# A change to a kernel

A Trainium2 kernel in raw Bass. Each change is traced through the code before it is run; then its result is given, and at the end why.

## The inputs

From the reference program:

~~~python
kernel_name = 'mk_gnn_ffn_d1_gnn_r8_c4d39d'
~~~

The reference program's inputs, by name, type and shape:

~~~text
x: float32 [6250, 256]
src: int32 [206250]
dst: int32 [206250]
L0_gnn_W0: float32 [256, 128]
L0_gnn_as0: float32 [8, 16]
L0_gnn_ad0: float32 [8, 16]
L0_gnn_b0: float32 [128]
L0_gnn_W1: float32 [256, 128]
L0_gnn_as1: float32 [8, 16]
L0_gnn_ad1: float32 [8, 16]
L0_gnn_b1: float32 [128]
L0_gnn_gamma: float32 [256]
L0_gnn_beta: float32 [256]
L0_ffn_Wg: float32 [256, 8]
L0_ffn_bg: float32 [8]
L0_ffn_W1: float32 [8, 256, 1024]
L0_ffn_b1: float32 [8, 1024]
L0_ffn_W2: float32 [8, 1024, 256]
L0_ffn_b2: float32 [8, 256]
~~~

## The kernel

This version passes the check below. Parts that the changes do not touch are left out, as marked.

~~~python
from contextlib import ExitStack
import numpy as np
import concourse.bass as bass
from concourse import mybir
F32 = mybir.dt.float32
I32 = mybir.dt.int32
ALU = mybir.AluOpType
ACT = mybir.ActivationFunctionType
AX = mybir.AxisListType
P = 128
N = 6250
D = 256
NT = -(-N // P)
NP = NT * P
TAIL = N - (NT - 1) * P
E = 206250
HD = 8
CH = 16
# ... lines 19 to 27 stand in the diff
BLK = 275
NBLK = E // BLK
BIG = 1e30
NEX = 8
HID = 1024
KD = D // P
MH = HID // P
# ... lines 35 to 37 left out
RB = 4
# ... lines 39 to 55 stand in the diff
    ctx = ExitStack()
    with ctx:
        def sb(name, shape, dt=F32):
            return ctx.enter_context(nc.sbuf_tensor(name, shape, dt))
        def sem(name):
            return ctx.enter_context(nc.semaphore(name))
# ... lines 62 to 65 left out
        table_rows = tables.rearrange("k n r -> (k n) r")
        adt = dram("adt", [NP, 2 * HD])
        srcp = dram("srcp", [P, C], I32)
        adstart = dram("adstart", [EP, 2 * HD])
        state = [dram("state0", [EP, ROWS]), dram("state1", [NP, ROWS])]
        degd = dram("degd", [NP, 1])
        hbd = dram("hbd", [NP, D])
        placed = dram("placed", [NEX * REG + P, ROWP])
# ... lines 74 to 82 stand in the diff
        shf = sb("shf", [P, P])
# ... lines 84 to 99 left out
        nmr = sb("nmr", [P, NT])
        hT4 = sb("hT4", [P, 2, 2 * D])
        hT = hT4[:, :, 0:D]
# ... lines 103 to 109 stand in the diff
        deg1 = sb("deg1", [P, J1])
        dneg = sb("dneg", [P, J1])
        ifirst = sb("ifirst", [P, 1], I32)
        node_count = sb("node_count", [P, 8, NT])
        carry_tab = sb("carry_tab", [P, 2, ROWS])
        sml = sb("sml", [P, 16])
# ... lines 116 to 122 stand in the diff
        share_of = sb("share_of", [P, 2, 5, 2, GRP, HD])
# ... lines 124 to 139 left out
        ps = [ctx.enter_context(nc.psum_tensor(f"ps{i}", [P, 512], F32)) for i in range(8)]
        held = [sem(f"held{i}") for i in range(5)]
        constants_made = sem("constants_made")
# ... lines 143 to 151 left out
        biased_ready = sem("biased_ready")
        biased_stored = sem("biased_stored")
# ... lines 154 to 156 left out
        adstart_cleared = sem("adstart_cleared")
# ... lines 158 to 168 left out
        edge_lists_used = sem("edge_lists_used")
# ... lines 170 to 174 left out
        block_gathered = [sem(f"block_gathered{i}") for i in range(AHEAD)]
# ... lines 176 to 180 left out
        chunk_adst_gathered = sem("chunk_adst_gathered")
# ... lines 182 to 203 stand in the diff
        chunks_turned = sem("chunks_turned")
# ... lines 205 to 237 left out
        group_normalised = sem("group_normalised")
# ... lines 239 to 245 stand in the diff
        tile_loaded = [sem("tile_loaded_a"), sem("tile_loaded_b")]
# ... lines 247 to 254 left out
        def hold(eng, which, s, value):
            eng.wait_ge(s, value)
            if not isinstance(value, int):
                eng.sem_inc(held[which], 1)
        def at_tile(t):
            return slice(t, t + 1) if isinstance(t, int) else bass.ds(t, 1)
        def counted_at(t):
            return [b for b in (2 * t - 6, 2 * t - 5) if 0 <= b < NT]
        def count_step(g):
            return max(g * GRP // 2 + 8, g * GRP + 4)
# ... lines 265 to 274 stand in the diff
        scr = AR[:, FB:FB + 1024]
# ... lines 276 to 325 stand in the diff
        term_buf = AR[:, at:at + GRP * D].rearrange("p (t d) -> p t d", d=D)
        at += GRP * D
        prs.append(AR[:, at:at + 2 * GRP * ROWP].rearrange("p (k t r) -> p k t r", k=2, r=ROWP))
# ... lines 329 to 335 left out
        at = 2 * NEX * KD * HID
# ... lines 337 to 342 left out
        hsT = [a.rearrange("p (m t) -> p m t", m=MH) for a in (AR[:, at:at + HID], zero[:, :])]
        at += HID
        ys = AR[:, at:at + 2 * D].rearrange("p (s d) -> p s d", s=2)
# ... lines 346 to 352 stand in the diff
            with nc.allow_non_contiguous_dma(reason="small tables, once"):
                sp.dma_start(blk_raw, dst.rearrange("(a b) -> a b", b=BLK)[:, 0:1].rearrange("a b -> b a")).then_inc(block_firsts_loaded, 16)
# ... lines 355 to 359 left out
                sp.dma_start(X[0:TAIL, NT - 1, :], x[(NT - 1) * P:N, :]).then_inc(x_loaded[NG - 1], 16)
# ... lines 361 to 364 left out
                for a, z in ((0, 112), (112, P - 1)):
                    sp.dma_start(srcI[a:z, :], src[a * C:z * C].rearrange("(p j) -> p j", j=C)).then_inc(edges_loaded, 16)
                sp.dma_start(srcI[P - 1:P, 0:E - (P - 1) * C], src[(P - 1) * C:E].rearrange("(a j) -> a j", a=1)).then_inc(edges_loaded, 16)
                sp.dma_start(idx1[:, 0, :], src[0:NP].rearrange("(p j) -> p j", j=J1)).then_inc(edges_loaded, 16)
                sp.dma_start(idx1[:, 1, :], dst[0:NP].rearrange("(p j) -> p j", j=J1)).then_inc(edges_loaded, 16)
                sp.wait_ge(constants_made, 1)
                for t in range(NT):
                    sp.wait_ge(row_copied, t + 1)
                    sp.dma_start(tables[:, t * P:(t + 1) * P, :].rearrange("k p r -> p k r"),
                                 row[:, t % RB, 0:2 * ROWT].rearrange("p (k r) -> p k r", k=2)).then_inc(row_stored[t % RB], 16)
                    if t < NB:
                        sp.dma_start(adstart_c[:, t * J * 2 * HD:(t + 1) * J * 2 * HD], zero[:, 0:J * 2 * HD]).then_inc(adstart_cleared, 16)
                    if t == 4 * GRP:
                        sp.wait_ge(edges_loaded, 80)
                        sp.dma_start(srcp, srcI).then_inc(src_stored, 16)
                    if t == 5 * GRP:
                        sp.wait_ge(src_stored, 16)
                        sp.dma_start(idx[:, 0, :], srcp[:, 0:J]).then_inc(idx_loaded[0], 16)
                sp.wait_ge(row_kept, NT)
                sp.dma_start(adt.rearrange("(t p) h -> p t h", p=P), scores[:, :, 0:2 * HD]).then_inc(adst_stored, 16)
                sp.wait_ge(starts_ready, NG)
                sp.dma_start(degd.rearrange("(t p) a -> p (t a)", p=P), node_count[:, 4, :]).then_inc(degrees_stored, 16)
# ... lines 387 to 434 stand in the diff
                    sp.dma_start(w2s[:, e, :, :], eW2[e].rearrange("(m p) d -> p m d", p=P)).then_inc(expert_weights_loaded, 16)
                def biased(g):
                    sp.dma_start(norm_x, hbd[g * GRP * P:(g + 1) * GRP * P, :].rearrange("(t p) d -> p t d", p=P)).then_inc(biased_loaded, 16)
                own(0)
                biased(0)
                for g in range(NG):
                    if g + 1 < NG:
# ... lines 442 to 483 left out
        def _(pool):
# ... lines 485 to 504 left out
            def fetch_blocks(n):
                pool.wait_ge(block_found, n + 1)
                for t in range(n * GRP, (n + 1) * GRP):
                    if n >= 2:
                        pool.wait_ge(block_counted, t - AHEAD + 1)
                    pool.indirect_dma_start(out=blkrow[t % AHEAD].bitcast(I32), out_offset=None, in_=dblk,
                                            in_offset=bass.IndirectOffsetOnAxis(ap=node_index[:, 0, t:t + 1], axis=0)).then_inc(block_gathered[t % AHEAD], 16)
            def scatter_scores(n):
                pool.wait_ge(starts_ready, n + 1)
                pool.wait_ge(row_kept, (n + 1) * GRP)
                for t in range(n * GRP, (n + 1) * GRP):
                    pool.indirect_dma_start(out=adstart, out_offset=bass.IndirectOffsetOnAxis(ap=node_index[:, 1, t:t + 1], axis=0),
                                            in_=scores[:, t, 0:2 * HD], in_offset=None, bounds_check=EP - 1, oob_is_err=False).then_inc(adst_scattered, 16)
            for n in range(NG):
                fetch_blocks(n)
            pool.wait_ge(adstart_cleared, 16 * NB)
            for n in range(NG):
                scatter_scores(n)
            for q in range(RB):
                pool.wait_ge(row_stored[q], 16 * (-(-(NT - q) // RB)))
# ... lines 525 to 572 stand in the diff
                    for t in range(GRP):
                        pool.indirect_dma_start(out=placed, out_offset=bass.IndirectOffsetOnAxis(ap=ipos[:, n % 2, k, t:t + 1], axis=0),
                                                in_=pr[n % 2][:, k, t, :], in_offset=None, bounds_check=NEX * REG + P - 1, oob_is_err=False).then_inc(tokens_placed[n % 2], 16)
# ... lines 576 to 607 left out
        def _(act):
            S = nc.scalar
# ... lines 610 to 633 left out
            for t in range(NT + 2):
# ... lines 635 to 638 left out
                if 2 <= t < NT + 2:
# ... lines 640 to 659 stand in the diff
                for t in range(GRP):
# ... lines 661 to 676 stand in the diff
                    m = n % GRP
                    act.wait_ge(carry_picked, n + 1)
                    S.copy(node_carries[:, g % 2].rearrange("p k t r -> p (k t r)")[:, 2 * m * ROWS:2 * (m + 1) * ROWS], ps[4 + n % 2][:, 0:2 * ROWS]).then_inc(carry_copied, 1)
            def share_exps(g):
                act.wait_ge(share_diffs_ready, g + 1)
                S.activation(share_of[:, g % 2, 0:3, :, :, :], share_of[:, g % 2, 0:3, :, :, :], ACT.Exp).then_inc(share_exps_ready, 1)
            def deviations(g, q):
# ... lines 684 to 691 stand in the diff
# ... lines 692 to 696 left out
                for t in range(GRP):
                    last = S.activation(conv_sum[:, t, :], conv_sum[:, t, :], ACT.Identity, bias=group_scale[:, 2, t:t + 1], scale=group_scale[:, 1, t:t + 1])
# ... lines 699 to 709 left out
                for t in range(GRP):
                    last = row_of(0, t)
                last.then_inc(first_rows_ready, 1)
                for t in range(0, GRP, 2):
                    w = min(2, GRP - t)
                    for q in range(w):
                        last = row_of(1, t + q)
# ... lines 717 to 895 left out
        def _(dve):
            dd = dve.drain
            V.memset(X[:, NT - 1, :], 0.0).then_inc(last_rows_cleared, 1)
            V.memset(node_count[:, :, :], 0.0)
            V.memset(same[:, 0:1], 0.0)
            V.memset(same1[:, 0:1], 0.0)
            dve.wait_ge(block_firsts_loaded, 16)
# ... lines 903 to 910 stand in the diff
                V.bn_stats(ln[:, t, :], X[:, t, :])
# ... lines 912 to 980 left out
            for k, to in enumerate((F, 2 * F + HD)):
                last = V.tensor_tensor(Wc[:, :, 2 * ROWT + (2 + k) * HD:2 * ROWT + (3 + k) * HD], Wc[:, :, to:to + HD],
# ... lines 983 to 995 left out
            for t in range(NT + 3):
# ... lines 997 to 1016 left out
                if t == 4 * GRP:
# ... lines 1018 to 1081 stand in the diff
                cc = C if k == 0 else J1
# ... lines 1083 to 1102 left out
                V.tensor_scalar(bare[:, k, 1, :], fin_[:, 5, :], -1.0, BIG, ALU.add, ALU.mult)
                V.tensor_tensor(fin_[:, 5, :], fin_[:, 5, :], fin_[:, 4, :], ALU.mult)
# ... lines 1105 to 1110 stand in the diff
            dd()
            V.tensor_tensor(sml[:, 8:10], sml[:, 2:4], sml[:, 4:6], ALU.mult).then_inc(links_ready, 1)
            V.scalar_tensor_tensor(own_score[:, :, :], scores[:, :, 2 * HD:], 0.2, scores[:, :, 2 * HD:], ALU.mult, ALU.max)
            def carry_table(k, n):
# ... lines 1115 to 1139 left out
                V.memset(sml[:, 1:2], 0.0).then_inc(carries_summed, 1)
# ... lines 1141 to 1143 left out
                V.tensor_copy(carry_tab[:, k, ROWT:ROWS], ps[1][:, 0:P].rearrange("p (h c) -> p h c", h=HD)[:, :, 0])
                dd()
# ... lines 1146 to 1166 stand in the diff
                V.tensor_tensor(X[:, g * GRP:(g + 1) * GRP, :], X[:, g * GRP:(g + 1) * GRP, :], bc(beta_spread.unsqueeze(1), [P, GRP, D]), ALU.add)
            dve.wait_ge(params_loaded, 16 * (6 + NEX))
# ... lines 1169 to 1192 stand in the diff
                    V.bn_stats(group_stats[:, t, :], src_[:, t, :])
# ... lines 1194 to 1460 left out
~~~

## The check

Each version is built for the chip and then run in the instruction-level simulator with its race detector on. The run must end, and the outputs must be finite and agree with the reference within bounds. A version can fail by a data race, a semaphore race, a deadlock, NaN or inf, wrong values, a read of memory that it has not written, or a refusal by the build. The simulator fills memory that was never written with NaN and refuses most reads of bytes that still belong to an earlier tile.

## Change 1, to the kernel above

~~~diff
--- before.py
+++ after.py
@@ -19,9 +19,12 @@
 F = HD * CH
 C = -(-E // P)
 EP = C * P
-J = 62
+J = 31
 NB = C // J
-PARTS = ((0, 38), (38, J - 38))
+NS = 3
+L = J + 1
+HL = 8 * L
+ENT = 9
 J1 = NP // P
 ROWT = F + HD
 ROWS = F + 2 * HD
@@ -39,17 +42,20 @@
 WR = 2 * ROWT + 4 * HD
 GRP = 7
 NG = NT // GRP
-GW = 2 * J * ROWS
+CO = (J, NP // P - J)
+TO = NS * J * ROWS
+XO = TO + ROWS * L
 REG = NP + P
 ROWP = D + 2
-AW = 37904
+AW = 38048
 EARLY1 = 6
 EARLY = 4
 MAGIC = 12582912.0
 AHEAD = 2 * GRP
-PEEL = 8
+PEEL = 9
+BS = (NB + 2) // NS
 assert SLOTS % 2 == 1
-assert NB * J == C and NBLK * BLK == E and NG * GRP == NT and NB % 2 == 0 and J1 <= J
+assert NB * J == C and NBLK * BLK == E and NG * GRP == NT and NB % NS == 1 and sum(CO) == J1 and max(CO) <= J
 def bc(ap, shape):
     return ap.to_broadcast(shape)
 def build(nc, x, src, dst, W0, as0, ad0, b0, W1, as1, ad1, b1, gamma, beta, Wg, bg, eW1, eb1, eW2, eb2, out):
@@ -74,9 +80,11 @@
         states0 = state[0].rearrange("(p j) r -> p (j r)", p=P)
         adstart_c = adstart.rearrange("(p j) r -> p (j r)", p=P)
         AR = sb("AR", [P, AW])
-        G = [AR[:, s * J * ROWS:(s + 1) * J * ROWS].rearrange("p (j r) -> p j r", r=ROWS) for s in range(2)]
-        X = AR[:, GW:GW + NT * D].rearrange("p (t d) -> p t d", d=D)
-        FB = GW + NT * D
+        G = [AR[:, s * J * ROWS:(s + 1) * J * ROWS].rearrange("p (j r) -> p j r", r=ROWS) for s in range(NS)]
+        T2 = AR[:, TO:TO + ROWS * L]
+        TS = T2.rearrange("p (f l) -> p f l", l=L)
+        X = AR[:, XO:XO + NT * D].rearrange("p (t d) -> p t d", d=D)
+        FB = XO + NT * D
         zero = sb("zero", [P, 1024])
         ident = sb("ident", [P, P])
         ones = sb("ones", [P, P])
@@ -103,7 +111,7 @@
         scores = sb("scores", [P, NT, 4 * HD])
         same1 = sb("same1", [P, J1])
         ends = sb("ends", [P, 8])
-        idx = sb("idx", [P, 2, J], I32)
+        idx = sb("idx", [P, NS, J], I32)
         carry = sb("carry", [P, ROWS])
         idx1 = sb("idx1", [P, 2, J1], I32)
         dst1 = sb("dst1", [P, J1])
@@ -116,7 +124,6 @@
         bcur = sb("bcur", [P, 2, MH])
         hrow = sb("hrow", [P, 2, D])
         node_index = sb("node_index", [P, 4, NT], I32)
-        adst_carry = sb("adst_carry", [P, HD])
         chunk_adst = sb("chunk_adst", [P, 2, 2 * HD])
         ifirst1 = sb("ifirst1", [P, 1], I32)
         one_hot_of = sb("one_hot_of", [P, 2, 2 * P])
@@ -182,22 +189,18 @@
         degrees_stored = sem("degrees_stored")
         degrees_loaded = sem("degrees_loaded")
         conv2_gathered = sem("conv2_gathered")
-        last_part_gathered = sem("last_part_gathered")
-        conv2_weight_diffs_ready = sem("conv2_weight_diffs_ready")
-        conv2_decay_diffs_ready = sem("conv2_decay_diffs_ready")
-        conv2_weights_ready = sem("conv2_weights_ready")
-        conv2_decays_ready = sem("conv2_decays_ready")
-        conv2_states_ready = sem("conv2_states_ready")
-        conv2_stored = sem("conv2_stored")
-        idx_loaded = [sem("idx_loaded_a"), sem("idx_loaded_b")]
-        adst_loaded = [sem("adst_loaded_a"), sem("adst_loaded_b")]
-        batch_gathered = [sem("batch_gathered_a"), sem("batch_gathered_b")]
-        batch_stored = [sem("batch_stored_a"), sem("batch_stored_b")]
+        idx_loaded = [sem(f"idx_loaded{s}") for s in range(NS)]
+        adst_loaded = [sem(f"adst_loaded{s}") for s in range(NS)]
+        adst_turned = sem("adst_turned")
+        batch_gathered = [sem(f"batch_gathered{s}") for s in range(NS)]
+        batch_stored = [sem(f"batch_stored{s}") for s in range(NS)]
         weight_diffs_ready = sem("weight_diffs_ready")
         decay_diffs_ready = sem("decay_diffs_ready")
         weights_ready = sem("weights_ready")
         decays_ready = sem("decays_ready")
-        batch_done = sem("batch_done")
+        entry_used = sem("entry_used")
+        rows_copied = sem("rows_copied")
+        scan_cleared = sem("scan_cleared")
         links_ready = sem("links_ready")
         last_states_spread = sem("last_states_spread")
         lasts_shifted = sem("lasts_shifted")
@@ -239,7 +242,6 @@
         group_scales_ready = sem("group_scales_ready")
         row_ids_copied = sem("row_ids_copied")
         answer_added = sem("answer_added")
-        conv2_adst_loaded = sem("conv2_adst_loaded")
         first_rows_ready = sem("first_rows_ready")
         tokens_placed = [sem("tokens_placed_a"), sem("tokens_placed_b")]
         expert_weights_loaded = sem("expert_weights_loaded")
@@ -265,10 +267,11 @@
         def exists(t):
             return not isinstance(t, int) or t < SLOTS
         V = nc.vector
+        KO = 2 * J * ROWS
         srcI = AR[:, 0:C].bitcast(I32)
         dstI = AR[:, C:2 * C].bitcast(I32)
         dstF = AR[:, 2 * C:3 * C]
-        blkrow = [AR[:, J * ROWS + i * BLK:J * ROWS + (i + 1) * BLK] for i in range(AHEAD)]
+        blkrow = [AR[:, KO + i * BLK:KO + (i + 1) * BLK] for i in range(AHEAD)]
         HB = NBLK // 2
         HJ = NBLK // 2 + 1
         assert AHEAD * BLK <= 4000 and NBLK == 2 * HB and HB <= 512
@@ -276,50 +279,54 @@
         junk = [AR[:, FB + 1024 + HJ * m:FB + 1024 + HJ * (m + 1)].bitcast(mybir.dt.bfloat16)[:, 0:NBLK] for m in range(GRP)]
         firsts = AR[:, 3 * C:3 * C + NBLK]
         row = AR[:, FB + 1024 + GRP * HJ:FB + 1024 + GRP * HJ + RB * WR].rearrange("p (s r) -> p s r", s=RB)
-        assert 1024 + GRP * HJ + RB * WR <= 5788 and 3 * C + NBLK <= J * ROWS
+        assert 1024 + GRP * HJ + RB * WR <= 4880 and 3 * C + NBLK <= KO
         norm_again = eb2b.rearrange("p e d -> p (e d)")[:, 0:GRP * D].rearrange("p (t d) -> p t d", d=D)
         bias_spread = ps[0][:, 0:D]
         beta_spread = ps[0][:, D:2 * D]
         def cut(a, n):
             return AR[:, FB + a:FB + a + n]
-        adst_in = cut(1820, 4 * J * HD).rearrange("p (s j k h) -> p s j k h", s=2, k=2, h=HD)
-        smask = ps[2][:, 0:J]
-        neg = ps[2][:, 64:64 + J]
-        adst_edge = ps[3][:, 0:J * HD].rearrange("p (j h) -> p j h", h=HD)
-        fifth = ps[4][:, 0:J * HD].rearrange("p (j h) -> p j h", h=HD)
-        run_max = ps[5][:, 0:J * HD].rearrange("p (j h) -> p j h", h=HD)
-        decays = ps[6][:, 0:J * HD].rearrange("p (j h) -> p j h", h=HD)
-        weights = ps[7][:, 0:J * HD].rearrange("p (j h) -> p j h", h=HD)
-        Z = cut(4300, J * HD).rearrange("p (j h) -> p j h", h=HD)
-        DW = cut(4796, 2 * J * HD).rearrange("p (k j h) -> p k j h", k=2, h=HD)
-        same = cut(5788, C)
-        blk = AR[0:1, FB + 5800:FB + 5800 + NBLK]
-        blk_raw = AR[0:1, FB + 5800 + NBLK:FB + 5800 + 2 * NBLK].bitcast(I32)
-        assert 5800 + 2 * NBLK <= 5788 + C
-        Wc = AR[:, J * ROWS + 4000:J * ROWS + 4000 + KD * WR].rearrange("p (k f) -> p k f", k=KD)
-        att = AR[:, J * ROWS + 5000:J * ROWS + 5000 + 4 * F].rearrange("p (k f) -> p k f", k=4)
-        ln = AR[:, J * ROWS + 4650:J * ROWS + 4650 + 6 * NT].rearrange("p (t s) -> p t s", s=6)
+        Z2 = cut(1152, HL)
+        W2 = cut(1152 + HL, HL)
+        R2 = cut(1152 + 2 * HL, HL)
+        adst_in = cut(1920, NS * J * 2 * HD).rearrange("p (s j k h) -> p s j k h", s=NS, k=2, h=HD)
+        AI2 = [cut(4880 + s * HL, HL) for s in range(NS)]
+        M2, N2 = ps[2][:, 0:HL], ps[2][:, HL:2 * HL]
+        E2, RM2 = ps[3][:, 0:HL], ps[3][:, HL:2 * HL]
+        WP2 = ps[7][:, 0:HL]
+        Z, W, R, M8, N8, E8, RM, WP = [a.rearrange("p (h l) -> p h l", l=L) for a in (Z2, W2, R2, M2, N2, E2, RM2, WP2)]
+        AI = [a.rearrange("p (h l) -> p h l", l=L) for a in AI2]
+        same = cut(5820, C)
+        def decay_of(e):
+            return ps[4 + e % 3][:, 0:HL if e == 0 else CH * L]
+        assert 1152 + 3 * HL <= 1920 and 1920 + NS * J * 2 * HD <= 3408 and 4880 + NS * HL <= 5820 and 5820 + C <= AW - FB
+        blk = AR[0:1, FB + 5832:FB + 5832 + NBLK]
+        blk_raw = AR[0:1, FB + 5832 + NBLK:FB + 5832 + 2 * NBLK].bitcast(I32)
+        assert 5832 + 2 * NBLK <= 5820 + C
+        Wc = AR[:, KO + 4000:KO + 4000 + KD * WR].rearrange("p (k f) -> p k f", k=KD)
+        att = AR[:, KO + 5000:KO + 5000 + 4 * F].rearrange("p (k f) -> p k f", k=4)
+        ln = AR[:, KO + 4650:KO + 4650 + 6 * NT].rearrange("p (t s) -> p t s", s=6)
         route_of = sb("route_of", [P, 6, GRP, NEX])
         tix = sb("tix", [P, GRP, 8], mybir.dt.uint32)
         top = sb("top", [P, GRP, 8])
-        last1 = cut(1152, ROWS)
-        rep = cut(1300, 4 * F).rearrange("p (k q f) -> p k q f", k=2, q=2)
+        last1 = cut(3408, ROWS)
+        rep = cut(3552, 4 * F).rearrange("p (k q f) -> p k q f", k=2, q=2)
         chunk_last = AR[:, FB:FB + 512].rearrange("p (k e) -> p k e", k=4)
         chunk_diff = AR[:, FB + 512:FB + 768].rearrange("p (k e) -> p k e", k=2)
         chunk_run = AR[:, FB + 768:FB + 1152].rearrange("p (k e) -> p k e", k=3)
-        at = 0
+        own_rows = AR[:, 0:4 * GRP * ROWT].rearrange("p (s k t r) -> p s k t r", s=2, k=2, r=ROWT)
+        at = J * ROWS
+        assert 4 * GRP * ROWT <= at
         node_states = AR[:, at:at + 4 * GRP * ROWS].rearrange("p (s k t r) -> p s k t r", s=2, k=2, r=ROWS)
         at += 4 * GRP * ROWS
+        assert at <= 2 * J * ROWS
         node_carries = AR[:, at:at + 4 * GRP * ROWS].rearrange("p (s k t r) -> p s k t r", s=2, k=2, r=ROWS)
         at += 4 * GRP * ROWS
-        own_rows = AR[:, at:at + 4 * GRP * ROWT].rearrange("p (s k t r) -> p s k t r", s=2, k=2, r=ROWT)
-        at += 4 * GRP * ROWT
         norm_x = AR[:, at:at + GRP * D].rearrange("p (t d) -> p t d", d=D)
         at += GRP * D
         assert EARLY1 * KD * HID <= at
         prs = [AR[:, at:at + 2 * GRP * ROWP].rearrange("p (k t r) -> p k t r", k=2, r=ROWP)]
         at += 2 * GRP * ROWP
-        assert at <= GW
+        assert at <= XO
         at = FB
         conv_sum = AR[:, at:at + GRP * D].rearrange("p (t d) -> p t d", d=D)
         at += GRP * D
@@ -346,7 +353,7 @@
         at += 2 * D
         assert at <= AW
         for e in range(1, EARLY + 1):
-            assert GW <= NEX * KD * HID + e * MH * D and NEX * KD * HID + (e + 1) * MH * D <= GW + (NG - EARLY + e - 1) * GRP * D
+            assert XO <= NEX * KD * HID + e * MH * D and NEX * KD * HID + (e + 1) * MH * D <= XO + (NG - EARLY + e - 1) * GRP * D
         block = ctx.enter_context(nc.Block())
         @block.sync
         def _(sp):
@@ -387,48 +394,49 @@
                 sp.wait_ge(degrees_stored, 16)
                 sp.dma_start(deg1[:, :], degd.rearrange("(p j) a -> p (j a)", p=P)).then_inc(degrees_loaded, 16)
                 sp.wait_ge(adst_scattered, 16 * NT)
-                sp.dma_start(adst_in[:, 1, 0:J1].rearrange("p j k h -> p (j k h)"), adstart[0:NP, :].rearrange("(p j) h -> p (j h)", p=P)).then_inc(conv2_adst_loaded, 16)
+                adstart1 = adstart[0:NP, :].rearrange("(p j) h -> p (j h)", p=P)
+                state1 = state[1].rearrange("(p j) r -> p (j r)", p=P)
+                for q, n in enumerate(CO):
+                    sp.dma_start(adst_in[:, 1 + q, 0:n].rearrange("p j k h -> p (j k h)"), adstart1[:, q * J * 2 * HD:(q * J + n) * 2 * HD]).then_inc(adst_loaded[1 + q], 16)
                 sp.dma_start(adst_in[:, 0].rearrange("p j k h -> p (j k h)"), adstart_c[:, 0:J * 2 * HD]).then_inc(adst_loaded[0], 16)
+                def fetch(s, b):
+                    sp.dma_start(idx[:, s, :], srcp[:, bass.ds(b * J, J)]).then_inc(idx_loaded[s], 16)
+                    sp.dma_start(adst_in[:, s].rearrange("p j k h -> p (j k h)"), adstart_c[:, bass.ds(b * (J * 2 * HD), J * 2 * HD)]).then_inc(adst_loaded[s], 16)
+                def fetch_and_store(s, b, more=True):
+                    hold(sp, 0, rows_copied, b + 3)
+                    if more:
+                        fetch(s, b + NS)
+                    sp.dma_start(states0[:, bass.ds(b * (J * ROWS), J * ROWS)], G[s].rearrange("p j r -> p (j r)")).then_inc(batch_stored[s], 16)
+                for q, n in enumerate(CO):
+                    sp.wait_ge(rows_copied, q + 1)
+                    fetch(1 + q, 1 + q)
+                    sp.dma_start(state1[:, q * J * ROWS:(q * J + n) * ROWS], G[1 + q][:, 0:n, :].rearrange("p j r -> p (j r)")).then_inc(batch_stored[1 + q], 16)
                 for dstt, v in ((b01[:, 0:F], b0), (b01[:, F:D], b1), (gam[:, :], gamma), (bet[:, :], beta), (bgb[:, :], bg)):
                     sp.dma_start(dstt, v.partition_broadcast(P)).then_inc(params_loaded, 16)
                 sp.dma_start(wg[:, :, :], Wg.rearrange("(k p) e -> p k e", p=P)).then_inc(params_loaded, 16)
                 for e in range(NEX):
                     sp.dma_start(eb1T[:, e, :], eb1[e].rearrange("(m p) -> p m", p=P)).then_inc(params_loaded, 16)
-                sp.wait_ge(constants_made, 1)
                 sp.dma_start(out[NP:NP + P, :], zero[:, 0:D]).then_inc(zeros_stored, 16)
-                sp.wait_ge(conv2_states_ready, 1)
-                sp.dma_start(state[1].rearrange("(p j) r -> p j r", p=P), G[1][:, 0:J1, :]).then_inc(conv2_stored, 16)
-                def fetch(s, b):
-                    sp.dma_start(idx[:, s, :], srcp[:, bass.ds(b * J, J)]).then_inc(idx_loaded[s], 16)
-                    sp.dma_start(adst_in[:, s].rearrange("p j k h -> p (j k h)"), adstart_c[:, bass.ds(b * (J * 2 * HD), J * 2 * HD)]).then_inc(adst_loaded[s], 16)
-                def fetch_and_store(s, b):
-                    fetch(1 - s, b + 1)
-                    if isinstance(b, int) and 1 <= b <= NG:
-                        sp.wait_ge(biased_ready, b)
-                        sp.dma_start(hbd[(b - 1) * GRP * P:b * GRP * P, :].rearrange("(t p) d -> p t d", p=P), norm_again).then_inc(biased_stored, 16)
-                    hold(sp, 0, batch_done, b + 1)
-                    sp.dma_start(states0[:, bass.ds(b * (J * ROWS), J * ROWS)], G[s].rearrange("p j r -> p (j r)")).then_inc(batch_stored[s], 16)
                 for b in range(PEEL):
-                    fetch_and_store(b % 2, b)
+                    if b >= 2:
+                        g = b - 2
+                        sp.wait_ge(biased_ready, g + 1)
+                        sp.dma_start(hbd[g * GRP * P:(g + 1) * GRP * P, :].rearrange("(t p) d -> p t d", p=P), norm_again).then_inc(biased_stored, 16)
+                    fetch_and_store(b % NS, b)
                 sp.wait_ge(biased_stored, 16 * NG)
                 sp.dma_start(eb2b[:, :, :], eb2.rearrange("e d -> (e d)").partition_broadcast(P)).then_inc(answer_biases_loaded, 16)
-                with sp.Fori(PEEL // 2, NB // 2 - 1) as i:
-                    for s in range(2):
-                        fetch_and_store(s, i * 2 + s)
-                sp.dma_start(idx[:, 1, :], srcp[:, (NB - 1) * J:]).then_inc(idx_loaded[1], 16)
-                sp.dma_start(adst_in[:, 1].rearrange("p j k h -> p (j k h)"), adstart_c[:, (NB - 1) * J * 2 * HD:]).then_inc(adst_loaded[1], 16)
-                sp.wait_ge(batch_done, NB - 1)
-                sp.dma_start(states0[:, (NB - 2) * J * ROWS:(NB - 1) * J * ROWS], G[0].rearrange("p j r -> p (j r)")).then_inc(batch_stored[0], 16)
-                for q, (a, n) in enumerate(PARTS):
-                    sp.wait_ge(batch_done, NB + q)
-                    sp.dma_start(states0[:, ((NB - 1) * J + a) * ROWS:((NB - 1) * J + a + n) * ROWS], G[1][:, a:a + n, :].rearrange("p j r -> p (j r)")).then_inc(batch_stored[1], 16)
+                with sp.Fori(PEEL // NS, NB // NS - 1) as i:
+                    for s in range(NS):
+                        fetch_and_store(s, i * NS + s)
+                for b in range(NB - 4, NB):
+                    fetch_and_store(b % NS, b, b + NS < NB)
                 def own(g):
                     if g >= 2:
                         sp.wait_ge(conv_sum_ready, g - 1)
                     for k in range(2):
                         sp.dma_start(own_rows[:, g % 2, k, :, :], tab[k][g * GRP * P:(g + 1) * GRP * P, :].rearrange("(t p) r -> p t r", p=P)).then_inc(own_rows_loaded[g % 2], 16)
-                for s in range(2):
-                    sp.wait_ge(batch_stored[s], 16 * (NB // 2 + s))
+                for s in range(NS):
+                    sp.wait_ge(batch_stored[s], 16 * BS)
                 def up_in(e):
                     sp.dma_start(w1s[:, e, :, :], eW1[e].rearrange("(k p) h -> p k h", p=P)).then_inc(expert_weights_loaded, 16)
                 def down_in(e):
@@ -525,48 +533,45 @@
             pool.wait_ge(edges_loaded, 80)
             pool.wait_ge(block_counted, NT)
             pool.wait_ge(edge_lists_used, 1)
-            for j in range(J1):
-                pool.indirect_dma_start(out=G[1][:, j, 0:ROWT], out_offset=None, in_=table_rows,
-                                        in_offset=bass.IndirectOffsetOnAxis(ap=idx1[:, 0, j:j + 1], axis=0)).then_inc(conv2_gathered, 16)
-            pool.wait_ge(edge_lists_used, 1)
+            def gather_conv2(q, n):
+                for j in range(n):
+                    pool.indirect_dma_start(out=G[1 + q][:, j, 0:ROWT], out_offset=None, in_=table_rows,
+                                            in_offset=bass.IndirectOffsetOnAxis(ap=idx1[:, 0, q * J + j:q * J + j + 1], axis=0)).then_inc(conv2_gathered, 16)
+            gather_conv2(0, CO[0])
             pool.wait_ge(adst_stored, 16)
             for k, a in enumerate((ifirst, ifirst1)):
                 pool.indirect_dma_start(out=chunk_adst[:, k, :], out_offset=None, in_=adt,
                                         in_offset=bass.IndirectOffsetOnAxis(ap=a[:, :], axis=0)).then_inc(chunk_adst_gathered, 16)
-            def gather_part(s, a, n, done):
-                for j in range(a, a + n):
+            gather_conv2(1, CO[1])
+            def gather(s):
+                for j in range(J):
                     pool.indirect_dma_start(out=G[s][:, j, 0:ROWT], out_offset=None, in_=table_rows,
-                                            in_offset=bass.IndirectOffsetOnAxis(ap=idx[:, s, j:j + 1], axis=0)).then_inc(done, 16)
-            def gather(s):
-                gather_part(s, 0, J, batch_gathered[s])
-            for s in range(2):
+                                            in_offset=bass.IndirectOffsetOnAxis(ap=idx[:, s, j:j + 1], axis=0)).then_inc(batch_gathered[s], 16)
+            for s in range(NS):
                 pool.wait_ge(idx_loaded[s], 16)
                 if s == 0:
                     pool.wait_ge(src_stored, 16)
-                if s == 1:
-                    pool.wait_ge(conv2_stored, 16)
+                else:
+                    pool.wait_ge(batch_stored[s], 16)
                 gather(s)
-            with pool.Fori(1, NB // 2 - 1) as i:
-                for s in range(2):
+            with pool.Fori(1, NB // NS) as i:
+                for s in range(NS):
                     hold(pool, 1, idx_loaded[s], i * 16 + 16)
-                    hold(pool, 1, batch_stored[s], i * 16)
+                    hold(pool, 1, batch_stored[s], i * 16 + (16 if s else 0))
                     gather(s)
-            for s in range(2):
-                pool.wait_ge(idx_loaded[s], 16 * (NB // 2))
-                pool.wait_ge(batch_stored[s], 16 * (NB // 2 - 1))
-                if s == 0:
-                    gather(s)
-                else:
-                    for (a, n), done in zip(PARTS, (batch_gathered[1], last_part_gathered)):
-                        gather_part(s, a, n, done)
+            pool.wait_ge(idx_loaded[0], 16 * BS)
+            pool.wait_ge(batch_stored[0], 16 * (BS - 1))
+            gather(0)
             def last_states(n, k):
                 for t in range(GRP):
                     pool.indirect_dma_start(out=node_states[:, n % 2, k, t, :], out_offset=None, in_=state[k],
                                             in_offset=bass.IndirectOffsetOnAxis(ap=node_index[:, 2 + k, n * GRP + t:n * GRP + t + 1], axis=0)).then_inc(last_states_gathered[n % 2], 16)
-            pool.wait_ge(batch_stored[0], 16 * (NB // 2))
+            pool.wait_ge(batch_stored[1], 16 * BS)
+            pool.wait_ge(batch_stored[2], 16)
             for n in range(2):
                 last_states(n, 1)
-            pool.wait_ge(batch_stored[1], 16 * (NB // 2 + 1))
+            pool.wait_ge(batch_stored[2], 16 * BS)
+            pool.wait_ge(batch_stored[0], 16 * BS)
             def place(n):
                 pool.wait_ge(places_ready, n + 1)
                 for k in range(2):
@@ -640,20 +645,35 @@
                     rows(t - 2)
                 for b in counted_at(t):
                     within(b)
-            act.wait_ge(conv2_weight_diffs_ready, 1)
-            S.activation(weights[:, 0:J1, :], DW[:, 1, 0:J1, :], ACT.Exp).then_inc(conv2_weights_ready, 1)
-            act.wait_ge(conv2_decay_diffs_ready, 1)
-            S.activation(decays[:, 0:J1, :], DW[:, 0, 0:J1, :], ACT.Exp).then_inc(conv2_decays_ready, 1)
             def carry_exps(n):
                 act.wait_ge(carry_diffs_ready, n + 1)
                 S.activation(chunk_diff[:, :, :], chunk_diff[:, :, :], ACT.Exp).then_inc(carry_exps_ready, 1)
-            carry_exps(0)
-            def batch_exps(Gs, n, nth):
-                hold(act, 2, weight_diffs_ready, nth)
-                S.activation(weights[:, 0:n, :], DW[:, 1, 0:n, :], ACT.Exp).then_inc(weights_ready, 1)
-                S.activation(Gs[:, :, F:ROWT], DW[:, 1, 0:n, :], ACT.Exp)
-                hold(act, 2, decay_diffs_ready, nth)
-                S.activation(decays[:, 0:n, :], DW[:, 0, 0:n, :], ACT.Exp).then_inc(decays_ready, 1)
+            def turn_adst(s, k, n, nth):
+                hold(act, 2, adst_loaded[s], nth)
+                S.copy(AI[s][:, :, 1:n + 1], adst_in[:, s, 0:n, k, :].rearrange("p j h -> p h j")).then_inc(adst_turned, 1)
+            def turn_first_adst(s, k, n):
+                act.wait_ge(adst_loaded[s], 16)
+                act.wait_ge(chunk_adst_gathered, 32)
+                S.copy(AI[s][:, :, 2:n + 1], adst_in[:, s, 1:n, k, :].rearrange("p j h -> p h j"))
+                S.copy(AI[s][:, :, 1], chunk_adst[:, k, k * HD:(k + 1) * HD]).then_inc(adst_turned, 1)
+            def batch_weights(q, n, conv2):
+                hold(act, 2, weight_diffs_ready, q + 1)
+                last = S.activation(WP[:, :, 1:n + 1], W[:, :, 1:n + 1], ACT.Exp)
+                if not conv2:
+                    last = S.activation(TS[:, F:ROWT, 1:n + 1], W[:, :, 1:n + 1], ACT.Exp)
+                last.then_inc(weights_ready, 1)
+            def batch_decays(q):
+                hold(act, 2, decay_diffs_ready, q + 1)
+                S.activation(decay_of(0), R2, ACT.Exp).then_inc(decays_ready, 1)
+                for e in range(1, ENT):
+                    if e >= NS:
+                        hold(act, 2, entry_used, q * ENT + (e - NS + 1))
+                    S.activation(decay_of(e).rearrange("p (c l) -> p c l", l=L), bc(R[:, e - 1, :].unsqueeze(1), [P, CH, L]), ACT.Exp).then_inc(decays_ready, 1)
+            def copy_back(q, s, n):
+                for a, z, e in ((0, F // 2, 1 + HD // 2), (F // 2, ROWS, ENT)):
+                    hold(act, 2, entry_used, q * ENT + e)
+                    last = S.copy(G[s][:, 0:n, a:z], TS[:, a:z, 1:n + 1].rearrange("p f j -> p j f"))
+                last.then_inc(rows_copied, 1)
             def normalise_again(g):
                 if g >= 1:
                     act.wait_ge(biased_stored, 16 * g)
@@ -661,16 +681,32 @@
                     n = g * GRP + t
                     last = S.activation(norm_again[:, t, :], X[:, n, :], ACT.Identity, bias=nmr[:, n:n + 1], scale=rstd[:, n:n + 1])
                 last.then_inc(norm_again_ready, 1)
+            act.wait_ge(scan_cleared, 1)
+            turn_first_adst(1, 1, CO[0])
+            batch_weights(0, CO[0], True)
+            turn_adst(2, 1, CO[1], 16)
+            batch_decays(0)
+            copy_back(0, 1, CO[0])
+            batch_weights(1, CO[1], True)
+            turn_first_adst(0, 0, J)
+            batch_decays(1)
+            copy_back(1, 2, CO[1])
+            def whole_batch(s, i, b, more=True):
+                if isinstance(b, int) and b >= 2 and b < PEEL:
+                    normalise_again(b - 2)
+                batch_weights(b + 2, J, False)
+                if more:
+                    turn_adst((s + 1) % NS, 0, J, i * 16 + 32)
+                batch_decays(b + 2)
+                copy_back(b + 2, s, J)
+                if isinstance(b, int) and b == 1:
+                    carry_exps(0)
             for b in range(PEEL):
-                if 1 <= b <= NG:
-                    normalise_again(b - 1)
-                batch_exps(G[b % 2], J, b + 1)
-            with act.Fori(PEEL // 2, NB // 2 - 1) as i:
-                for s in range(2):
-                    batch_exps(G[s], J, i * 2 + (s + 1))
-            batch_exps(G[0], J, NB - 1)
-            for q, (a, n) in enumerate(PARTS):
-                batch_exps(G[1][:, a:a + n, :], n, NB + q)
+                whole_batch(b % NS, b // NS, b)
+            with act.Fori(PEEL // NS, NB // NS) as i:
+                for s in range(NS):
+                    whole_batch(s, i, i * NS + s)
+            whole_batch(0, NB // NS, NB - 1, False)
             carry_exps(1)
             def carries(g):
                 for n in range(g * GRP, (g + 1) * GRP):
@@ -684,8 +720,8 @@
                 act.wait_ge(group_variance_ready, 2 * g + q + 1)
                 S.activation(group_scale[:, 0, :], group_mv[:, :, 1], ACT.Sqrt).then_inc(group_deviation_ready, 1)
                 act.wait_ge(group_scales_ready, 2 * g + q + 1)
-            for s in range(2):
-                act.wait_ge(batch_stored[s], 16 * (NB // 2 + s))
+            for s in range(1, NS):
+                act.wait_ge(batch_stored[s], 16 * BS)
             carries(0)
             share_exps(0)
             for g in range(NG):
@@ -903,8 +939,6 @@
             V.tensor_copy(blk, blk_raw).then_inc(block_firsts_ready, 1)
             dve.wait_ge(constants_made, 2)
             V.tensor_scalar(nidh[:, :], nid[:, :], 0.5, None, ALU.add).then_inc(node_half_ready, 1)
-            V.memset(carry[:, :], 0.0)
-            V.memset(adst_carry[:, :], 0.0)
             def gather_stats(t):
                 if t % GRP == 0:
                     dve.wait_ge(x_loaded[t // GRP], 32 if t // GRP == NG - 1 else 16)
@@ -1018,64 +1052,72 @@
                     edge_marks()
                 if m == GRP - 1 and g + 1 < NG:
                     scales(g + 1)
-            def scan_batch(Gs, n, msk, adv, weight, ready):
-                wait_weights, wait_decays, weight_diffs, decay_diffs = ready
-                z, r, w = Z[:, 0:n, :], DW[:, 0, 0:n, :], DW[:, 1, 0:n, :]
-                ng, fz, m, rp, wp = neg[:, 0:n], fifth[:, 0:n, :], run_max[:, 0:n, :], decays[:, 0:n, :], weights[:, 0:n, :]
-                V.tensor_scalar(ng, msk, -1.0, BIG, ALU.add, ALU.mult)
-                V.tensor_tensor(z, Gs[:, :, F:ROWT], adv, ALU.add)
-                dd()
-                V.tensor_scalar(fz, z, 0.2, None, ALU.mult)
-                dd()
-                V.tensor_tensor(z, z, fz, ALU.max)
+            def marks(q, s, n, msk, last=False):
+                hold(dve, 4, adst_turned, q + 1)
+                V.tensor_copy(M8[:, :, 1:n + 1], bc(msk.unsqueeze(1), [P, HD, n]))
+                dd()
+                V.tensor_scalar(N2, M2, -1.0, BIG, ALU.add, ALU.mult)
+                V.tensor_tensor_scan(E2, M2, AI2[s], 0.0, ALU.mult, ALU.add)
+                dd()
+                if not last:
+                    V.tensor_copy(AI[(s + 1) % NS][:, :, 0], E8[:, :, n])
+            def scan_batch(q, s, n, weight=None):
+                js = slice(1, n + 1)
+                V.tensor_tensor(Z[:, :, js], G[s][:, 0:n, F:ROWT].rearrange("p j h -> p h j"), E8[:, :, js], ALU.add)
+                dd()
+                V.tensor_scalar(E8[:, :, js], Z[:, :, js], 0.2, None, ALU.mult)
+                dd()
+                V.tensor_tensor(Z[:, :, js], Z[:, :, js], E8[:, :, js], ALU.max)
                 dd()
                 if weight is not None:
-                    V.tensor_tensor(z, z, bc(dneg[:, 0:n].unsqueeze(2), [P, n, HD]), ALU.add)
+                    V.tensor_tensor(Z[:, :, js], Z[:, :, js], bc(dneg[:, q * J:q * J + n].unsqueeze(1), [P, HD, n]), ALU.add)
                     dd()
-                for h in range(HD):
-                    V.tensor_tensor_scan(m[:, :, h], ng, z[:, :, h], carry[:, ROWT + h:ROWT + h + 1], ALU.add, ALU.max)
-                dd()
-                V.tensor_tensor(w, z, m, ALU.subtract).then_inc(weight_diffs, 1)
-                mg = Gs[:, :, ROWT:ROWS]
-                V.tensor_copy(mg, m)
-                dd()
-                V.tensor_tensor(r[:, 1:n, :], mg[:, 0:n - 1, :], m[:, 1:n, :], ALU.subtract)
-                V.tensor_tensor(r[:, 0, :], carry[:, ROWT:ROWS], m[:, 0, :], ALU.subtract)
-                dd()
-                V.tensor_tensor(r, r, bc(ng.unsqueeze(2), [P, n, HD]), ALU.add).then_inc(decay_diffs, 1)
-                wait_weights()
+                V.tensor_tensor_scan(RM2, N2, Z2, 0.0, ALU.add, ALU.max)
+                dd()
+                V.tensor_tensor(W[:, :, js], Z[:, :, js], RM[:, :, js], ALU.subtract).then_inc(weight_diffs_ready, 1)
+                if not (isinstance(q, int) and q == 0):
+                    hold(dve, 4, rows_copied, q)
+                V.tensor_copy(TS[:, ROWT:ROWS, js], RM[:, :, js])
+                V.tensor_copy(Z[:, :, 0], RM[:, :, n])
+                dd()
+                V.tensor_tensor(R[:, :, js], TS[:, ROWT:ROWS, 0:n], RM[:, :, js], ALU.subtract)
+                dd()
+                V.tensor_tensor(R[:, :, js], R[:, :, js], N8[:, :, js], ALU.add).then_inc(decay_diffs_ready, 1)
+                hold(dve, 4, weights_ready, q + 1)
                 if weight is not None:
-                    V.tensor_tensor(Gs[:, :, F:ROWT], wp, bc(weight.unsqueeze(2), [P, n, HD]), ALU.mult)
+                    V.tensor_tensor(TS[:, F:ROWT, js], WP[:, :, js], bc(weight.unsqueeze(1), [P, HD, n]), ALU.mult)
                     dd()
-                    V.tensor_copy(wp, Gs[:, :, F:ROWT])
+                    V.tensor_copy(WP[:, :, js], TS[:, F:ROWT, js])
                     dd()
-                V.tensor_tensor(Gs[:, :, 0:F].rearrange("p j (h c) -> p j h c", h=HD), Gs[:, :, 0:F].rearrange("p j (h c) -> p j h c", h=HD),
-                                bc(wp.unsqueeze(3), [P, n, HD, CH]), ALU.mult)
-                wait_decays()
-                dd()
-                for h in range(HD):
-                    V.tensor_tensor_scan(Gs[:, :, F + h], rp[:, :, h], Gs[:, :, F + h], carry[:, F + h:F + h + 1], ALU.mult, ALU.add)
-                for f in range(F):
-                    V.tensor_tensor_scan(Gs[:, :, f], rp[:, :, f // CH], Gs[:, :, f], carry[:, f:f + 1], ALU.mult, ALU.add)
-                dd()
-            def spread(k, s, n):
-                for h in range(HD):
-                    V.tensor_tensor_scan(adst_edge[:, 0:n, h], smask[:, 0:n], adst_in[:, s, 0:n, k, h], adst_carry[:, h:h + 1], ALU.mult, ALU.add)
-                dd()
+                V.tensor_tensor(TS[:, 0:F, js].rearrange("p (h c) j -> p h c j", h=HD), G[s][:, 0:n, 0:F].rearrange("p j (h c) -> p h c j", h=HD),
+                                bc(WP[:, :, js].unsqueeze(2), [P, HD, CH, n]), ALU.mult)
+                dd()
+                for e in range(ENT):
+                    a, z = (F * L, ROWT * L) if e == 0 else ((e - 1) * CH * L, e * CH * L)
+                    hold(dve, 4, decays_ready, q * ENT + (e + 1))
+                    V.tensor_tensor_scan(T2[:, a:z], decay_of(e), T2[:, a:z], 0.0, ALU.mult, ALU.add).then_inc(entry_used, 1)
+                dd()
+                V.tensor_copy(TS[:, :, 0], TS[:, :, n])
             dve.wait_ge(degrees_loaded, 16)
             V.tensor_scalar(dneg[:, :], deg1[:, :], 0.0, -BIG, ALU.is_equal, ALU.mult)
             dve.wait_ge(row_copied, NT)
-            V.tensor_copy(smask[:, 0:J1], same1[:, :])
-            dve.wait_ge(conv2_adst_loaded, 16)
-            dve.wait_ge(chunk_adst_gathered, 32)
-            V.tensor_copy(adst_in[:, 1, 0, 1, :], chunk_adst[:, 1, HD:2 * HD])
+            V.memset(T2, 0.0)
+            for a in (*AI2, Z2, W2, M2):
+                V.memset(a, 0.0)
+            V.memset(R2, -BIG)
             dd()
-            spread(1, 1, J1)
-            dve.wait_ge(conv2_gathered, 16 * J1)
-            scan_batch(G[1][:, 0:J1, :], J1, smask[:, 0:J1], adst_edge[:, 0:J1, :], deg1[:, :],
-                       (lambda: dve.wait_ge(conv2_weights_ready, 1), lambda: dve.wait_ge(conv2_decays_ready, 1), conv2_weight_diffs_ready, conv2_decay_diffs_ready))
-            V.tensor_copy(last1, G[1][:, J1 - 1, :]).then_inc(conv2_states_ready, 1)
+            V.memset(sml[:, 1:2], 0.0).then_inc(scan_cleared, 1)
+            for q, n in enumerate(CO):
+                marks(q, 1 + q, n, same1[:, q * J:q * J + n])
+                dve.wait_ge(conv2_gathered, 16 * (q * J + n))
+                scan_batch(q, 1 + q, n, deg1[:, q * J:q * J + n])
+            V.tensor_copy(last1, TS[:, :, CO[1]])
             dd()
+            def whole_batch(s, i, b, last=False):
+                marks(b + 2, s, J, same[:, bass.ds(b * J, J)], last)
+                hold(dve, 4, batch_gathered[s], (i + 1) * (16 * J))
+                scan_batch(b + 2, s, J)
+            whole_batch(0, 0, 0)
             fin_ = scr[:, 64:64 + 8 * NT].rearrange("p (k t) -> p k t", k=8)
             for k in range(2):
                 top_ = float(EP if k == 0 else N)
@@ -1105,6 +1147,7 @@
                 dd()
                 V.tensor_scalar(node_count[:, 5 + k, :], fin_[:, 5, :], -1.0, None, ALU.add)
                 dd()
+            whole_batch(1, 0, 1)
             dve.wait_ge(lasts_shifted, 1)
             V.tensor_tensor(sml[:, 2:4], ps[1][:, 0:2], ends[:, 2:4], ALU.is_equal)
             V.tensor_tensor(sml[:, 4:6], ends[:, 0:2], ends[:, 2:4], ALU.is_equal)
@@ -1146,21 +1189,6 @@
                 V.tensor_copy(sml[:, 2:3], sml[:, 8:9]).then_inc(carry_table_ready, 1)
                 dd()
             carry_table(1, 0)
-            def arrive(s, i, b):
-                hold(dve, 4, adst_loaded[s], i * 16 + 16)
-                if isinstance(b, int) and b == 0:
-                    V.tensor_copy(adst_in[:, 0, 0, 0, :], chunk_adst[:, 0, 0:HD])
-                V.tensor_copy(smask, same[:, bass.ds(b * J, J)])
-                dd()
-                spread(0, s, J)
-                V.tensor_copy(adst_carry[:, :], adst_edge[:, J - 1, :])
-            def whole_batch(s, i, b):
-                arrive(s, i, b)
-                hold(dve, 4, batch_gathered[s], (i + 1) * (16 * J))
-                scan_batch(G[s], J, smask, adst_edge, None,
-                           (lambda: hold(dve, 4, weights_ready, b + 1), lambda: hold(dve, 4, decays_ready, b + 1), weight_diffs_ready, decay_diffs_ready))
-                V.tensor_copy(carry[:, :], G[s][:, J - 1, :]).then_inc(batch_done, 1)
-                dd()
             def add_biases(g):
                 dve.wait_ge(norm_again_ready, g + 1)
                 V.tensor_tensor(norm_again, norm_again, bc(bias_spread.unsqueeze(1), [P, GRP, D]), ALU.add).then_inc(biased_ready, 1)
@@ -1169,24 +1197,15 @@
             V.tensor_copy(bias_spread, b01[:, :])
             V.tensor_copy(beta_spread, bet[:, :])
             dd()
-            for b in range(PEEL):
-                if 1 <= b <= NG:
-                    add_biases(b - 1)
-                whole_batch(b % 2, b // 2, b)
-            with dve.Fori(PEEL // 2, NB // 2 - 1) as i:
-                for s in range(2):
-                    whole_batch(s, i, i * 2 + s)
-            whole_batch(0, NB // 2 - 1, NB - 2)
-            arrive(1, NB // 2 - 1, NB - 1)
-            for q, (a, n) in enumerate(PARTS):
-                if q == 0:
-                    dve.wait_ge(batch_gathered[1], (NB // 2 - 1) * 16 * J + 16 * n)
-                else:
-                    dve.wait_ge(last_part_gathered, 16 * n)
-                scan_batch(G[1][:, a:a + n, :], n, smask[:, a:a + n], adst_edge[:, a:a + n, :], None,
-                           (lambda: dve.wait_ge(weights_ready, NB + q), lambda: dve.wait_ge(decays_ready, NB + q), weight_diffs_ready, decay_diffs_ready))
-                V.tensor_copy(carry[:, :], G[1][:, a + n - 1, :]).then_inc(batch_done, 1)
-                dd()
+            for b in range(2, PEEL):
+                add_biases(b - 2)
+                whole_batch(b % NS, b // NS, b)
+            with dve.Fori(PEEL // NS, NB // NS) as i:
+                for s in range(NS):
+                    whole_batch(s, i, i * NS + s)
+            whole_batch(0, NB // NS, NB - 1, True)
+            V.tensor_copy(carry[:, :], TS[:, :, J])
+            dd()
             carry_table(0, 1)
             def layer_stats(src_, g, q, next_one_hot=None):
                 for t in range(GRP):
~~~

### Trace

1. Hunks in order.
- Constants: J 62→31, NB=52, NS=3, L=32, HL=256, ENT=9, CO=(31,18), TO=13392, XO=18000, FB=30544, PEEL=9, BS=18.
- Buffers: three G slots (0, 4464, 8928), the transposed state T2 at 13392..18000, idx with three rows, adst_carry gone.
- Semaphores: conv2's own ones go, except `conv2_gathered`. Slot lists have three members. `adst_turned`, `entry_used`, `rows_copied` and `scan_cleared` are new.
- Layout: Z2, W2, R2, AI2, same, last1 and rep in the cut area. M2/N2 in ps[2], E2/RM2 in ps[3], decays in ps[4..6], WP2 in ps[7]. own_rows, node_states, node_carries and norm_x move.
- SP, Pool, ACT and DVE: batches rewritten, conv2 becomes q=0,1, and batch b becomes q=b+2.

2. Space. Cut area: 1152+768=1920; 1920+1488=3408; last1 ends at 3552 and rep at 4064; row ends at 1024+2632+1216=4872, under 4880; AI2 ends at 5648; same ends at 7432, under 7504. Asserts: 52%3=1, 31+18=49, 5586 under 8928. SBUF grows by 144-31-8=105 words; the total is not printed.

3. Does T2 overlap Wc (12928..13536), ln and att? Yes, but `V.memset(T2, 0.0)` comes after `dve.wait_ge(row_copied, NT)`, when every projected row has left PSUM. The last matmul has therefore read Wc; that line closes it.

4. Operands. Each new DVE instruction has at most one PSUM tensor input: `E2, M2, AI2[s]`, `RM2, N2, Z2`, `W = Z - RM`, `R + N8`, `T2 = decay, T2`. The Trainium skill's PSUM page allows one. A decay entry is at most 16*32=512 fp32, exactly one bank.

5. Scan arithmetic. Column 0 holds the carry: M is 0 there, R is -BIG, so the decay is 0 and the scan state becomes `TS[:, :, 0]`. The running max restarts from Z column 0. Does layer 1 start from conv2's carry, where zeros stood before? It does, but `V.memset(same[:, 0:1], 0.0)` makes the first mark 0 (the lines that fill the other columns of same are left out). N is then -1e30 and the decay is 0. For n=18, columns 19..31 keep finite values of part 0 and the next head's column 0 cuts them off. This closes.

6. Decay banks. Entry e goes to bank 4+e%3 after `entry_used` reaches q*9+e-2, which is the count once entry e-3 is used. Entries 0..2 follow `decay_diffs_ready`, which DVE posts after the previous batch's scans. No ACT write meets a DVE read in one bank. WP2 sits alone in ps[7], written after `weight_diffs_ready`.

7. Loop counts. Slot 0 has batches 0..51 by threes, 18 stores. Slots 1 and 2 have one conv2 store and 17 batches each, also 18: BS agrees. `turn_adst` waits i*16+32. From batch 0 that is adst_loaded[1]=32 (conv2's load, then `fetch(1, 1)`); from s=2 it is slot 0 at 16*(i+2). A middle trip, i=5, s=1: batch 17 in slot 2 needs 112, which is 16*(5+2). SP covers 0..8, 9..47, 48..51; Pool's last gather is slot 0, i=17, waiting 288 and 272; DVE and ACT run 9..50 and then 51. No cycle appears: SP passes rows_copied 1 and 2 on conv2 alone, before the params load that DVE awaits after batch 1.

8. Gathers of conv2. Pool issues `gather_conv2(0, CO[0])`, 31 DMAs into G[1], then two for chunk_adst, then `gather_conv2(1, CO[1])`, 18 DMAs into G[2]. All 49 do `.then_inc(conv2_gathered, 16)`. Between the two calls Pool waits only `adst_stored`, which says nothing about the first 31. DVE waits `conv2_gathered, 16 * (q * J + n)`: 496 for q=0, 784 for q=1.
Can 496 be reached before column 30 has landed? The 18 later DMAs can add up to 288 while some of the first 31 are unfinished. The Trainium skill's DMA page says the 16 engines finish independently, nothing orders DMAs across them, and two DMAs in flight on one semaphore can satisfy a wait before the earlier has fully landed. For example, 30 of the first plus one of the second gives 496. DVE might then read `G[1][:, 0:n, F:ROWT]` with a column still in flight. The wait for 784 is the total and is sound. The former code waited for all 16*J1 at once, and gave the last batch's second part the separate `last_part_gathered`. So the 496 wait may be met by different increments: likely a semaphore race.

9. Do other shared semaphores repeat this? `batch_gathered[s]` is refilled only after `batch_stored[s]`, hence after DVE used the slot. `adst_loaded[s]` and `idx_loaded[s]` are refilled after `rows_copied`. `chunk_adst_gathered` is awaited at its total, 32. These close.

10. Reuse of T2 at the end. norm_x now begins at 4464+4032+4032=12528 and ends at 14320, overlapping T2 from 13392. SP's `biased(0)` writes it after `batch_stored` reaches 288 in each slot. That chain goes back through `rows_copied` to the last `entry_used`. After that increment DVE still runs `V.tensor_copy(TS[:, :, 0], TS[:, :, n])` and `V.tensor_copy(carry[:, :], TS[:, :, J])`. No increment of DVE after those two lies between them and SP's DMA; SP's lines from the waits to `biased(0)` are printed. Rows 0..28 of T2 are touched by both: a second fault, an unordered access, met much later. In time the copies would normally be done before the store's round trip ends.

11. G and TS reuse. copy_back writes G[s] after entries 0..4 and then all nine are used, when DVE has read G[s]. DVE writes TS[ROWT:ROWS] and TS[0:F] only after `rows_copied` reaches q. node_states lies in G[1], awaited by `batch_stored[1], 16 * BS`; node_carries in G[1] and G[2] is awaited by ACT for both. These hold.

12. Weighing. The scan arithmetic, banks and slot counts hold. The first fault met is likely the 496 wait of conv2, as a wait that increments of later gathers may meet. The norm_x overlap comes at the end. The forecast is a semaphore race on `conv2_gathered`, with a data race as the next candidate.

Verdict before the run: it fails with a semaphore race (chance of passing: 5 in 100).

### Result

The version deadlocked.

~~~text
DeadlockException: Deadlock detected!
simulate(): machine quiescent with 6 timeline(s) still parked — deadlock:
  The program has branches, so an instruction said to be still to come may never run.
  Core 0: PL is stuck at I-793 (EventSemaphore, just before kernel.py:524): adstart_cleared (Sem126) is 784 and must be >= 832. Everything found on this core that adds to it has run; SP I-222 (DMACopy, kernel.py:383) is the last in program order.
  Core 0: SP is stuck at I-230 (DMACopy, kernel.py:400): adst_scattered (Sem165) is 0 and must be >= 784. PL I-796 (DMACopy, kernel.py:524) would add 16, but comes 2 instructions after I-793, where PL is stuck; 48 more instructions would add to it.
  Core 0: ACT is stuck at I-2926 (EventSemaphore, just before kernel.py:657): adst_loaded1 (Sem174) is 0 and must be >= 16. SP I-230 (DMACopy, kernel.py:400) would add 16, but SP is stuck at it; 5 more instructions would add to it.
  Core 0: DVE is stuck at I-6202 (TensorCopy, kernel.py:1057): adst_turned (Sem176) is 0 and must be >= 1. ACT I-2928 (TensorCopy, kernel.py:658) would add 1, but comes 2 instructions after I-2926, where ACT is stuck; 14 more instructions would add to it.
  Core 0: PE is stuck at I-4348 (EventSemaphore, just before kernel.py:819): last_states_spread (Sem191) is 0 and must be >= 1. DVE I-6461 (Memset, kernel.py:1163) would add 1, but comes 208 instructions after I-6202, where DVE is stuck; 1 more instruction would add to it.
~~~

## Trying a fix

Pool, before the score scatters, reads `adstart_cleared` at 784 and needs 832. SP's clears sit under `if t < NB:` inside `for t in range(NT)`. The change halved `J` to 31, so `NB` went from 26 to 52, beyond `NT` = 49: 49 clears give 784, while `16 * NB` is 832. The last three blocks are never cleared. SP then waits for scatters, ACT for `adst_loaded1`, DVE for `adst_turned`, PE for DVE. The repair issues clears 49 to 51 before the wait on `row_kept`; lowering Pool's count would leave unwritten rows. No other printed loop bounds `NB` by `NT`. Step 10 holds behind it: SP must await DVE's carry copy before `norm_x` covers T2; for step 8, Pool is made to await the first conv2 gathers before adding to their count.

~~~diff
--- before.py
+++ after.py
@@ -388,4 +388,6 @@
                         sp.wait_ge(src_stored, 16)
                         sp.dma_start(idx[:, 0, :], srcp[:, 0:J]).then_inc(idx_loaded[0], 16)
+                for t in range(NT, NB):
+                    sp.dma_start(adstart_c[:, t * J * 2 * HD:(t + 1) * J * 2 * HD], zero[:, 0:J * 2 * HD]).then_inc(adstart_cleared, 16)
                 sp.wait_ge(row_kept, NT)
                 sp.dma_start(adt.rearrange("(t p) h -> p t h", p=P), scores[:, :, 0:2 * HD]).then_inc(adst_stored, 16)
@@ -438,4 +440,5 @@
                 for s in range(NS):
                     sp.wait_ge(batch_stored[s], 16 * BS)
+                sp.wait_ge(scan_cleared, 2)
                 def up_in(e):
                     sp.dma_start(w1s[:, e, :, :], eW1[e].rearrange("(k p) h -> p k h", p=P)).then_inc(expert_weights_loaded, 16)
@@ -543,4 +546,5 @@
                 pool.indirect_dma_start(out=chunk_adst[:, k, :], out_offset=None, in_=adt,
                                         in_offset=bass.IndirectOffsetOnAxis(ap=a[:, :], axis=0)).then_inc(chunk_adst_gathered, 16)
+            pool.wait_ge(conv2_gathered, 16 * CO[0])
             gather_conv2(1, CO[1])
             def gather(s):
@@ -1205,5 +1209,5 @@
                     whole_batch(s, i, i * NS + s)
             whole_batch(0, NB // NS, NB - 1, True)
-            V.tensor_copy(carry[:, :], TS[:, :, J])
+            V.tensor_copy(carry[:, :], TS[:, :, J]).then_inc(scan_cleared, 1)
             dd()
             carry_table(0, 1)
~~~

The three extra clears bring `adstart_cleared` to 832 and cover all 1612 columns. The later conv2 increments now follow the first 496. `scan_cleared` reaches 2 at the carry copy, long after ACT's wait for 1, so SP's wait closes the T2 overlap without a new semaphore. No new cycle appears: DVE's batches need nothing that SP issues after its new wait. The risk is another fault in the rewritten scan, or at left-out lines, hidden by the early deadlock. Chance of passing: 66 in 100.

The patched version failed with a data race.

~~~text
RaceCondition: Single-core race (core 0)
WRITE(AR) without proper synchronization with prior op READ(AR) which is Activation instruction #189, but this WRITE is only synchronized with Activation instructions through #187.
Prior Instruction I-2983 : ACT TensorCopy wait:S[entry_used]>=18 out=[dt.float32@AR_set+8992:[[38048, 128], [144, 18], [1, 80]]] in=[dt.float32@AR_set+15441:[[38048, 128], [1, 18], [32, 80]]]  update:S[rows_copied]++1
Current Instruction I-2986 : ACT Activation out=[dt.float32@AR_set+17489:[[38048, 128], [32, 8], [1, 31]]] in=[dt.float32@AR_set+31953:[[38048, 128], [32, 8], [1, 31]], 0, 1, 0] func=ActivationFunctionType.Exp  update:S[weights_ready]++1
~~~

### A second try, on top of the first

The deadlock is gone; its early stop hid this race. The prior operation, I-2983, is the second ACT copy of `copy_back(1, 2, CO[1])`: it reads 18 columns of `TS` fields 64 to 143. The current one, I-2986, is the `TS[:, F:ROWT, 1:n + 1]` Exp of `batch_weights(2, J, False)` on the same fields, 128 to 135. Between them ACT waits only `weight_diffs_ready`, which DVE posts before its own wait for `rows_copied`, so ACT is synchronized with itself only through #187, not with read #189. The new write of `TS` by ACT brought this, in later batches too. The repair is a wait on `rows_copied` reaching q between the two Exps; `WP` lies in PSUM and may go first.

~~~diff
--- before.py
+++ after.py
@@ -665,4 +665,5 @@
                 last = S.activation(WP[:, :, 1:n + 1], W[:, :, 1:n + 1], ACT.Exp)
                 if not conv2:
+                    hold(act, 2, rows_copied, q)
                     last = S.activation(TS[:, F:ROWT, 1:n + 1], W[:, :, 1:n + 1], ACT.Exp)
                 last.then_inc(weights_ready, 1)
~~~

Before batch q, ACT has issued exactly q increments of `rows_copied`, so the wait is met by its own finished copies and cannot deadlock, and later increments follow it in program order. It covers peeled, looped and last batches alike. The other printed ACT writes follow DVE's consumption of the earlier data. What remains is risk in the scan's values, in the first use of reused areas at left-out lines, and in the late handover of `T2`. Chance of passing: 72 in 100.

The patched version passed the check.

The run confirms that the three clears release Pool and that the wait on `rows_copied` removes the race between ACT's read and write of `TS`; the patched version was not run on a chip. Both faults are cured. No run tested the `conv2_gathered` or `scan_cleared` hunk alone. The former gives up the overlap of the first 31 conv2 gathers with the last 18; a semaphore per part would keep it.

## Why change 1 failed

Two rules decide the case, the first from the code: a wait must not exceed the increments that can reach it. The earlier kernel was protected by `NB` = 26, below the 49 trips of the loop that holds the clears. A chip would hang too, since no instruction raises the semaphore further (not run).

The second rule is the one that the check applied in the next run: an ACT instruction that writes, from another buffer, over columns that ACT's own earlier compute instruction reads needs a wait or an explicit drain that covers that read. The message shows that the order was missing; no run shows that a chip would write those columns before the earlier read is done. The former `batch_exps` read `DW` and wrote `weights`, `decays` and `Gs`, and ACT had no copy out of the buffer it wrote, so no such pair arose there.

The trace in hindsight. Step 7 recounted the new slot semaphores and ended with "No cycle appears", but never visited `if t < NB:` and `pool.wait_ge(adstart_cleared, 16 * NB)`. Both are unchanged lines. Step 1 already had `NB` at 52; setting it beside the 49 trips would have shown the shortfall.

Step 8 called the 496 wait on `conv2_gathered` a race, and step 12 ranked it first. Pool stopped before those gathers, and both patched versions carried the added Pool wait. Step 8 missed an order: DVE first waits for `adst_turned`, which ACT posts behind its wait on `chunk_adst_gathered` at its total, 32; those two gathers follow the first 31 on Pool's queue, and by the DMA page each engine's increment lands only after its earlier writes, so the first 31 had landed before DVE's wait.

Step 10's overlap of `norm_x` with T2 was not reached either before `scan_cleared` closed it.

Step 11 ended with "These hold" after checking only DVE's writes of TS. ACT's own write of `TS[:, F:ROWT, 1:n + 1]` in `batch_weights`, over columns that the previous `copy_back` reads, was not examined; the second run stopped on it.

To carry over. When a tiling constant changes, recompute every unchanged line that uses it or a count derived from it. In particular, compare a guard such as `if t < NB` with the trip count of the loop around it, and then with the wait on what that loop increments. When an engine begins to read a buffer that it also writes, check its writes against its own earlier reads as well as against other engines.
